# Transformer decoder block with quantised self-attention, cross-attention and routed low-rank experts

A Trainium2 kernel in Tile, and a series of changes to it. Each change is traced through the code, then its result is given.

The first phase sums weight magnitudes over 32 lane chunks into `sums`, derives the scales in `wscale`, and rounds the weights to ternary BF16 in `wqkv` and `wo`. For each of four batches it normalises and quantises the tokens, projects and rotates queries and keys, runs grouped attention with `score_max` one step ahead of `attend`, and stores the residual to `x1d`. The second phase reads `x1d` and runs masked cross-attention over 64 context tokens with block-diagonal keys in `diag`, then a top-1 routed low-rank expert layer. TensorE writes PSUM, VectorE and ScalarE evacuate it, and gpsimd does elementwise work and stores. The framework derives all semaphores and slot releases from the recorded reads and writes of each tile.

## The inputs

The reference program's inputs, by name, type and shape:

~~~text
x: float32 [4, 512, 1024]
ctx_4096: float32 [4, 64, 1024]
mask_SxS2_bk0: bool [512, 64]
L0_attn_ln_w: float32 [1024]
L0_attn_ln_b: float32 [1024]
L0_attn_Wq: float32 [1024, 1024]
L0_attn_Wk: float32 [256, 1024]
L0_attn_Wv: float32 [256, 1024]
L0_attn_Wo: float32 [1024, 1024]
L0_xattn_w_q: float32 [1024, 1024]
L0_xattn_w_k: float32 [256, 1024]
L0_xattn_w_v: float32 [256, 1024]
L0_xattn_w_out: float32 [1024, 1024]
L0_ffn_route_w: float32 [8, 1024]
L0_ffn_A: float32 [8, 16, 1024]
L0_ffn_Bw: float32 [8, 1024, 16]
~~~

## The kernel

This version passes the check below.

~~~python
from contextlib import ExitStack
import concourse.bass as bass
import concourse.tile as tile
from concourse import mybir
from concourse.masks import make_identity
from concourse._compat import with_exitstack
F32 = mybir.dt.float32
BF16 = mybir.dt.bfloat16
U8 = mybir.dt.uint8
AF = mybir.ActivationFunctionType
ALU = mybir.AluOpType
AX = mybir.AxisListType
PSUM = bass.MemoryType.PSUM
DRAM = bass.MemoryType.DRAM
P = 128
B, S, D = 4, 512, 1024
S2 = 64
NH, NG, R, DH = 32, 8, 4, 32
NE, RANK = 8, 16
KC = D // P
TT = S // P
KV = NG * DH
LN_EPS = 1e-5
SM_SCALE = DH**-0.5
NLANE, NLANE_KV, LCHUNK = D * D // 16, D * KV // 16, 2048
MAGIC = 12582912.0
F32_MAX = 3.4028234663852886e38
KW = DH + 1
KROW = NG * KW + 64 - KW
QROW = D + DH
def _spread(steps, n):
    return [steps[len(steps) * i // n : len(steps) * (i + 1) // n] for i in range(n)]
@with_exitstack
def decoder_block(ctx: ExitStack, tc: tile.TileContext, x, ctxT, mask, ln_w, ln_b, lanes_qo, lanes_kv, wqkvT, woT,
                  w_qT, w_kvT, w_outT, arT, bwT, rope, out):
    nc = tc.nc
    const = ctx.enter_context(tc.tile_pool(name="const", bufs=1))
    small = ctx.enter_context(tc.tile_pool(name="small", bufs=3))
    dram = ctx.enter_context(tc.tile_pool(name="dram", bufs=1, space=DRAM))
    x1d = [dram.tile([S, D], F32, tag=f"x1d{b}", name=f"x1d{b}") for b in range(B)]
    ident = const.tile([P, P], F32, name="ident")
    make_identity(nc, ident)
    identb = const.tile([P, P], BF16, name="identb")
    nc.vector.tensor_copy(identb, ident)
    def rsqrt_eps(o, var, n):
        t = small.tile([P, n], F32, tag=f"rs_t{n}", name="rs_t")
        nc.vector.tensor_scalar(t, var, LN_EPS, None, ALU.add)
        s = small.tile([P, n], F32, tag=f"rs_s{n}", name="rs_s")
        nc.scalar.activation(s, t, AF.Sqrt)
        r = small.tile([P, n], F32, tag=f"rs_r{n}", name="rs_r")
        nc.vector.reciprocal(r, s)
        a = small.tile([P, n], F32, tag=f"rs_a{n}", name="rs_a")
        nc.vector.tensor_tensor(a, r, r, ALU.mult)
        nc.vector.tensor_tensor(a, a, t, ALU.mult)
        nc.vector.tensor_scalar(a, a, -0.5, 1.5, ALU.mult, ALU.add)
        nc.vector.tensor_tensor(o, r, a, ALU.mult)
    def mean_var(mv, t, xt):
        st = small.tile([P, 2, 6], F32, tag="bnst", name="bnst")
        for h in range(2):
            nc.vector.bn_stats(st[:, h, :], xt[:, h * 512 : (h + 1) * 512])
        nc.vector.bn_aggr(mv[:, t, :], st.rearrange("p a b -> p (a b)"))
    with ExitStack() as one:
        wpool = one.enter_context(tc.tile_pool(name="w1", bufs=1))
        wqkv = wpool.tile([P, KC, D + 2 * KV], BF16, name="wqkv")
        wo = wpool.tile([P, KC, D], BF16, name="wo")
        wscale = wpool.tile([P, 8], F32, name="wscale")
        wdeq = wscale[:, 4:8]
        g_bc = wpool.tile([P, D], F32, name="g_bc")
        b_bc = wpool.tile([P, D], F32, name="b_bc")
        rope_sb = wpool.tile([P, TT, 2 * DH], F32, name="rope_sb")
        nc.sync.dma_start(out=rope_sb, in_=rope.rearrange("(t p) d -> p t d", p=P))
        nc.sync.dma_start(out=g_bc, in_=ln_w.partition_broadcast(P))
        nc.sync.dma_start(out=b_bc, in_=ln_b.partition_broadcast(P))
        state = []
        for s in range(2):
            q_tok = wpool.tile([P, TT, QROW], F32, name=f"q_tok{s}")
            k_tok = wpool.tile([P, TT, KROW], F32, name=f"k_tok{s}")
            v_tok = wpool.tile([P, TT, KROW], F32, name=f"v_tok{s}")
            nc.gpsimd.memset(q_tok[:, :, D:], 0.0)
            for t in (k_tok, v_tok):
                nc.gpsimd.memset(t[:, :, NG * KW :], 0.0)
                heads = t[:, :, : NG * KW].rearrange("p t (g c) -> p t g c", c=KW)
                for tt in range(TT):
                    nc.gpsimd.memset(heads[:, tt, :, DH:], 1.0)
            state.append((q_tok, k_tok, v_tok))
        xp = one.enter_context(tc.tile_pool(name="xp", bufs=2 * TT))
        yp = one.enter_context(tc.tile_pool(name="yp", bufs=3))
        xqp = one.enter_context(tc.tile_pool(name="xqp", bufs=2))
        xqtp = one.enter_context(tc.tile_pool(name="xqtp", bufs=TT + 1))
        bp = one.enter_context(tc.tile_pool(name="bp", bufs=2))
        csp = one.enter_context(tc.tile_pool(name="csp", bufs=2))
        ps_sc = one.enter_context(tc.tile_pool(name="ps_sc", bufs=2, space=PSUM))
        ps_pv = one.enter_context(tc.tile_pool(name="ps_pv", bufs=1, space=PSUM))
        ps_mm = one.enter_context(tc.tile_pool(name="ps_mm", bufs=3, space=PSUM))
        xs = {}
        def quantise(src, deq):
            amax = small.tile([P, 1], F32, tag="amax", name="amax")
            nc.vector.tensor_reduce(amax, src, AX.X, ALU.max, apply_absolute_value=True)
            nc.vector.tensor_scalar(amax, amax, 1e-5, None, ALU.max)
            sc = small.tile([P, 1], F32, tag="qsc", name="qsc")
            nc.vector.reciprocal(sc, amax)
            nc.vector.tensor_scalar(sc, sc, 127.0, None, ALU.mult)
            nc.vector.reciprocal(deq, sc)
            yq = yp.tile([P, D], F32, tag="y", name="yq")
            nc.vector.tensor_scalar(yq, src, sc, MAGIC, ALU.mult, ALU.add)
            xq = xqp.tile([P, D], BF16, name="xq")
            nc.vector.tensor_scalar(xq, yq, MAGIC, 127.0, ALU.subtract, ALU.min)
            pt = ps_mm.tile([P, KC, P], BF16, tag="mm", name="pt")
            for kc in range(KC):
                nc.tensor.transpose(pt[:, kc, :], xq[:, kc * P : (kc + 1) * P], identb)
            xqT = xqtp.tile([P, KC, P], BF16, name="xqT")
            nc.scalar.copy(xqT, pt)
            return xqT
        def prepare(b):
            q_tok, k_tok, v_tok = state[b % 2]
            env = {}
            def load():
                mv = bp.tile([P, TT, 2], F32, name="mv")
                xs[b] = []
                for tt in range(TT):
                    xt = xp.tile([P, D], F32, name="xt")
                    nc.sync.dma_start(out=xt, in_=x[b, tt * P : (tt + 1) * P, :])
                    xs[b].append(xt)
                for tt in range(TT):
                    mean_var(mv, tt, xs[b][tt])
                var = mv[:, :, 1]
                r1 = bp.tile([P, TT], F32, name="r1")
                rsqrt_eps(r1, var, TT)
                v2 = bp.tile([P, TT], F32, name="v2")
                nc.vector.tensor_tensor(v2, r1, r1, ALU.mult)
                nc.vector.tensor_tensor(v2, v2, var, ALU.mult)
                r = bp.tile([P, TT], F32, name="r")
                rsqrt_eps(r, v2, TT)
                nc.vector.tensor_tensor(r, r, r1, ALU.mult)
                env.update(mv=mv, r=r)
            def norm(tt):
                y = yp.tile([P, D], F32, tag="y", name="y")
                nc.vector.tensor_scalar(
                    y, xs[b][tt], env["mv"][:, tt, 0:1], env["r"][:, tt : tt + 1], ALU.subtract, ALU.mult
                )
                nc.gpsimd.tensor_tensor(y, y, g_bc, ALU.mult)
                nc.gpsimd.tensor_tensor(y, y, b_bc, ALU.add)
                if tt == 0:
                    env["deq"] = bp.tile([P, TT], F32, name="deq_x")
                env[tt] = quantise(y, env["deq"][:, tt : tt + 1])
            def scales(tt):
                sc = small.tile([P, 3], F32, tag="sc3", name="sc3")
                nc.vector.tensor_scalar(sc, wdeq[:, 0:3], env["deq"][:, tt : tt + 1], None, ALU.mult)
                csq = csp.tile([P, 2 * DH], F32, name="csq")
                nc.vector.tensor_scalar(csq, rope_sb[:, tt, :], sc[:, 0:1], SM_SCALE, ALU.mult, ALU.mult)
                csk = csp.tile([P, 2 * DH], F32, name="csk")
                nc.vector.tensor_scalar(csk, rope_sb[:, tt, :], sc[:, 1:2], None, ALU.mult)
                env[tt, "sc"] = (sc, csq, csk)
            def project(tt, c0):
                ps = ps_mm.tile([P, 512], F32, tag="mm", name="ps_qkv")
                for kc in range(KC):
                    nc.tensor.matmul(
                        ps, lhsT=env[tt][:, kc, :], rhs=wqkv[:, kc, c0 : c0 + 512],
                        start=(kc == 0), stop=(kc == KC - 1),
                    )
                return ps
            def rotate(dst, src, cs, n):
                h2 = DH // 2
                t = yp.tile([P, 2, n, DH], F32, tag="y", name="rot")
                nc.vector.tensor_tensor(
                    t[:, 0], src, cs[:, None, 0:DH].to_broadcast([P, n, DH]), ALU.mult
                )
                nc.vector.tensor_tensor(
                    t[:, 1, :, 0:h2], src[:, :, h2:DH],
                    cs[:, None, DH : DH + h2].to_broadcast([P, n, h2]), ALU.mult,
                )
                nc.vector.tensor_tensor(
                    t[:, 1, :, h2:DH], src[:, :, 0:h2],
                    cs[:, None, DH + h2 : 2 * DH].to_broadcast([P, n, h2]), ALU.mult,
                )
                nc.gpsimd.tensor_tensor(dst, t[:, 0], t[:, 1], ALU.add)
            def queries(tt):
                scales(tt)
                sc, csq, csk = env[tt, "sc"]
                for j in range(2):
                    ps = project(tt, j * 512)
                    rotate(
                        q_tok[:, tt, j * 512 : (j + 1) * 512].rearrange("p (h d) -> p h d", d=DH),
                        ps.rearrange("p (h d) -> p h d", d=DH), csq, NH // 2,
                    )
            def keys(tt):
                sc, csq, csk = env[tt, "sc"]
                ps = project(tt, D)
                kv = ps.rearrange("p (a g d) -> p a g d", a=2, d=DH)
                own = lambda t: t[:, tt, : NG * KW].rearrange("p (g c) -> p g c", c=KW)[:, :, 0:DH]
                rotate(own(k_tok), kv[:, 0], csk, NG)
                nc.scalar.activation(own(v_tok), kv[:, 1], AF.Copy, scale=sc[:, 2:3])
            norms = [lambda tt=tt: norm(tt) for tt in range(TT)]
            rest = []
            for tt in range(TT):
                rest += [lambda tt=tt: queries(tt), lambda tt=tt: keys(tt)]
            return [load] + norms, rest
        def score_max(b, g):
            q_tok, k_tok, _ = state[b % 2]
            pk = ps_mm.tile([P, S], F32, tag="mm", name="pk")
            for tt in range(TT):
                nc.tensor.transpose(
                    pk[0:64, tt * P : (tt + 1) * P], k_tok[:, tt, g * KW : g * KW + 64], ident
                )
            kA = kap.tile([P, S], F32, name="kA")
            nc.scalar.copy(kA[0:64, :], pk[0:64, :])
            nc.vector.tensor_copy(kA[64:128, :], pk[0:64, :])
            qA = qap.tile([P, 2, S], F32, name="qA")
            for e in range(2):
                pq = ps_mm.tile([P, S], F32, tag="mm", name="pq")
                for tt in range(TT):
                    c0 = g * P + e * DH
                    nc.tensor.transpose(pq[:, tt * P : (tt + 1) * P], q_tok[:, tt, c0 : c0 + P], ident)
                (nc.scalar.copy if e else nc.vector.tensor_copy)(qA[:, e, :], pq)
            mx = small.tile([P, TT, R], F32, tag="mx", name="mx")
            for e in range(2):
                for tt in range(TT):
                    sc = ps_sc.tile([P, 2, S], F32, tag="sc", name="sc1")
                    for j in range(2):
                        nc.tensor.matmul(
                            sc[:, j, :], lhsT=qA[64 * j : 64 * j + DH, e, tt * P : (tt + 1) * P],
                            rhs=kA[64 * j : 64 * j + DH, :], start=True, stop=True,
                        )
                    nc.vector.tensor_reduce(mx[:, tt, 2 * e : 2 * e + 2], sc, AX.X, ALU.max, negate=True)
            pm = ps_mm.tile([P, S], F32, tag="mm", name="pm")
            for tt in range(TT):
                nc.tensor.transpose(pm[0:R, tt * P : (tt + 1) * P], mx[:, tt, :], ident)
            nm = nmp.tile([R, S], F32, name="nm")
            nc.scalar.copy(nm, pm[0:R, :])
            for e in range(2):
                for j in range(2):
                    h = 2 * e + j
                    nc.sync.dma_start(
                        out=qA[64 * j + DH : 64 * j + DH + 1, e, :], in_=nm[h : h + 1, :]
                    )
            return qA, kA
        def attend(b, g, qA, kA):
            q_tok, _, v_tok = state[b % 2]
            o_view = q_tok[:, :, 0:D].rearrange("p t (g j e d) -> p g e t j d", g=NG, j=2, e=2)
            for e in range(2):
                pv = ps_pv.tile([P, S], F32, tag="pv", name="pv")
                for kt in range(TT):
                    sc = ps_sc.tile([P, 2, S], F32, tag="sc", name="sc2")
                    for j in range(2):
                        nc.tensor.matmul(
                            sc[:, j, :], lhsT=kA[64 * j : 64 * j + KW, kt * P : (kt + 1) * P],
                            rhs=qA[64 * j : 64 * j + KW, e, :], start=True, stop=True,
                        )
                    pT = ptp.tile([P, 2, S], F32, name="pT")
                    nc.scalar.activation(pT, sc, AF.Exp)
                    for j in range(2):
                        nc.tensor.matmul(
                            pv[64 * j : 64 * j + 64, :], lhsT=v_tok[:, kt, g * KW : g * KW + 64],
                            rhs=pT[:, j, :], start=(kt == 0), stop=(kt == TT - 1),
                        )
                oT = otp.tile([P, S], F32, name="oT")
                nc.vector.tensor_copy(oT, pv)
                po = ps_mm.tile([P, TT, 2, 64], F32, tag="mm", name="po")
                for tt in range(TT):
                    nc.tensor.transpose(
                        po[:, tt].rearrange("p j c -> p (j c)"), oT[:, tt * P : (tt + 1) * P], ident
                    )
                rden = small.tile([P, TT, 2], F32, tag="rden", name="rden")
                nc.vector.reciprocal(rden, po[:, :, :, DH])
                nc.vector.tensor_tensor(
                    o_view[:, g, e], po[:, :, :, 0:DH],
                    rden[:, :, :, None].to_broadcast([P, TT, 2, DH]), ALU.mult,
                )
        def output(b):
            q_tok = state[b % 2][0]
            def step(tt):
                deq = small.tile([P, 1], F32, tag="deq", name="deq")
                oqT = quantise(q_tok[:, tt, 0:D], deq)
                so = small.tile([P, 1], F32, tag="so", name="so")
                nc.vector.tensor_tensor(so, deq, wdeq[:, 3:4], ALU.mult)
                xt = xs[b][tt]
                for j in range(2):
                    ps = ps_mm.tile([P, 512], F32, tag="mm", name="ps_o")
                    for kc in range(KC):
                        nc.tensor.matmul(
                            ps, lhsT=oqT[:, kc, :], rhs=wo[:, kc, j * 512 : (j + 1) * 512],
                            start=(kc == 0), stop=(kc == KC - 1),
                        )
                    half = xt[:, j * 512 : (j + 1) * 512]
                    nc.vector.scalar_tensor_tensor(half, ps, so, half, ALU.mult, ALU.add)
                nc.gpsimd.dma_start(out=x1d[b][tt * P : (tt + 1) * P, :], in_=xt)
            return [lambda tt=tt: step(tt) for tt in range(TT)]
        early, late = prepare(0)
        with tc.tile_pool(name="raw", bufs=2) as raw, tc.tile_pool(name="lanes", bufs=3) as lanes:
            acc = None
            for c in range(NLANE // LCHUNK):
                rows = 64 if c < NLANE_KV // LCHUNK else 32
                cut = slice(c * LCHUNK, (c + 1) * LCHUNK)
                t = lanes.tile([64, LCHUNK], F32, name="lane")
                nc.sync.dma_start(out=t[0:32, :], in_=lanes_qo[:, cut])
                if rows == 64:
                    nc.sync.dma_start(out=t[32:64, :], in_=lanes_kv[:, cut])
                nc.scalar.activation(t[0:rows, :], t[0:rows, :], AF.Abs)
                if acc is None:
                    sums = wpool.tile([64, NLANE // LCHUNK], F32, name="sums")
                nc.vector.tensor_scalar(
                    t[0:rows, :], t[0:rows, :], 1.0, 0.0 if acc is None else acc[0:rows, :],
                    ALU.mult, ALU.add, accum_out=sums[0:rows, c : c + 1],
                )
                acc = sums[:, c : c + 1]
                if c % 4 == 1 and early:
                    early.pop(0)()
            for step in early:
                step()
            last = wpool.tile([64, 1], F32, name="last")
            nc.vector.tensor_copy(last[0:32, :], acc[0:32, :])
            nc.vector.tensor_copy(last[32:64, :], sums[32:64, NLANE_KV // LCHUNK - 1 : NLANE_KV // LCHUNK])
            pl = ps_mm.tile([1, 64], F32, tag="mm", name="pl")
            nc.tensor.transpose(pl, last, ident[0:64, 0:64])
            row = wpool.tile([1, 4, 2, 2, 2, 2], F32, name="row")
            nc.vector.tensor_copy(row.rearrange("o w a b c d -> o (w a b c d)"), pl)
            s1 = wpool.tile([1, 4, 2, 2, 2], F32, name="s1")
            nc.vector.tensor_tensor(
                s1.rearrange("o w a c d -> o (w a) (c d)"),
                row[:, :, :, 0].rearrange("o w a c d -> o (w a) (c d)"),
                row[:, :, :, 1].rearrange("o w a c d -> o (w a) (c d)"), ALU.add,
            )
            s2 = wpool.tile([1, 4, 2, 2], F32, name="s2")
            nc.vector.tensor_tensor(s2, s1[:, :, 0], s1[:, :, 1], ALU.add)
            s3 = wpool.tile([1, 4, 2], F32, name="s3")
            nc.vector.tensor_tensor(s3, s2[:, :, :, 0], s2[:, :, :, 1], ALU.add)
            s4 = wpool.tile([1, 4], F32, name="s4")
            nc.vector.tensor_tensor(s4, s3[:, :, 0], s3[:, :, 1], ALU.add)
            nc.vector.tensor_scalar(s4[:, 0:2], s4[:, 0:2], 1.0 / (D * D), 1e-5, ALU.mult, ALU.max)
            nc.vector.tensor_scalar(s4[:, 2:4], s4[:, 2:4], 1.0 / (D * KV), 1e-5, ALU.mult, ALU.max)
            sd = wpool.tile([1, 2, 4], F32, name="sd")
            for i, w in enumerate((0, 2, 3, 1)):
                nc.vector.reciprocal(sd[:, 0, i : i + 1], s4[:, w : w + 1])
            nc.vector.reciprocal(sd[:, 1, :], sd[:, 0, :])
            nc.gpsimd.partition_broadcast(wscale, sd.rearrange("o a w -> o (a w)"))
            cuts = [(wqkvT, 0, D, wqkv, 0), (wqkvT, D, KV, wqkv, 1), (wqkvT, D + KV, KV, wqkv, 2), (woT, 0, D, wo, 3)]
            for src, c0, n, dst, i in cuts:
                view = src[:, c0 : c0 + n].rearrange("(kc p) o -> p kc o", p=P)
                step = 2 * D // n
                for kc in range(0, KC, step):
                    w = raw.tile([P, step, n], F32, tag="raw", name="w")
                    nc.scalar.dma_start(out=w, in_=view[:, kc : kc + step, :])
                    nc.vector.tensor_scalar(w, w, wscale[:, i : i + 1], 1.0, ALU.mult, ALU.min)
                    nc.vector.tensor_scalar(w, w, -1.0, MAGIC, ALU.max, ALU.add)
                    nc.vector.tensor_scalar(
                        dst[:, kc : kc + step, c0 : c0 + n], w, MAGIC, None, ALU.subtract
                    )
        qap = one.enter_context(tc.tile_pool(name="qap", bufs=2))
        kap = one.enter_context(tc.tile_pool(name="kap", bufs=2))
        ptp = one.enter_context(tc.tile_pool(name="ptp", bufs=3))
        otp = one.enter_context(tc.tile_pool(name="otp", bufs=2))
        nmp = one.enter_context(tc.tile_pool(name="nmp", bufs=2))
        for step in late:
            step()
        ahead = score_max(0, 0)
        todo = []
        for i in range(B * NG):
            b, g = divmod(i, NG)
            if g == 0:
                todo = _spread((output(b - 1) if b else []) + (sum(prepare(b + 1), []) if b + 1 < B else []), NG - 1)
            now = ahead
            if i + 1 < B * NG:
                ahead = score_max((i + 1) // NG, (i + 1) % NG)
            if g < NG - 1:
                for step in todo[g]:
                    step()
            attend(b, g, *now)
        for step in output(B - 1):
            step()
    with ExitStack() as two:
        wpool = two.enter_context(tc.tile_pool(name="w2", bufs=1))
        k2T = wpool.tile([P, 2, B * S2], F32, name="k2T")
        v2 = wpool.tile([P, B, NG, 2 * DH], F32, name="v2")
        m_sb = wpool.tile([P, TT, S2], F32, name="m_sb")
        m_off = wpool.tile([P, TT, S2], F32, name="m_off")
        first = wpool.tile([P, NE], F32, name="first")
        wq2 = wpool.tile([P, KC, D], F32, name="wq2")
        wout = wpool.tile([P, KC, D], F32, name="wout")
        ar = wpool.tile([P, KC, P + NE], F32, name="ar")
        bw = wpool.tile([P, D], F32, name="bw")
        diag = [wpool.tile([P, R * S2], F32, name=f"diag{s}") for s in range(2)]
        with tc.tile_pool(name="w2raw", bufs=1) as raw, tc.tile_pool(
            name="w2ps", bufs=2, space=PSUM
        ) as wps:
            cT = raw.tile([P, KC, B * S2], F32, name="cT")
            nc.sync.dma_start(out=cT, in_=ctxT.rearrange("(kc p) t -> p kc t", p=P))
            wkv2 = raw.tile([P, KC, 2 * KV], F32, name="wkv2")
            nc.sync.dma_start(out=wkv2, in_=w_kvT.rearrange("(kc p) o -> p kc o", p=P))
            m8 = raw.tile([P, TT, S2], U8, name="m8")
            nc.sync.dma_start(out=m8, in_=mask.rearrange("(t p) k -> p t k", p=P))
            for kc in range(0, KC, 2):
                nc.sync.dma_start(
                    out=wq2[:, kc : kc + 2, :],
                    in_=w_qT.rearrange("(kc p) o -> p kc o", p=P)[:, kc : kc + 2, :],
                )
            nc.vector.tensor_copy(m_sb, m8)
            nc.vector.tensor_scalar(m_off, m_sb, 1.0, F32_MAX, ALU.subtract, ALU.mult)
            for e in range(NE):
                nc.gpsimd.memset(first[:, e : e + 1], float(NE - e))
            for t in diag:
                nc.gpsimd.memset(t, 0.0)
            nc.gpsimd.memset(v2, 0.0)
            for ft in range(2):
                ps = wps.tile([P, B * S2], F32, name="ps_k2")
                for kc in range(KC):
                    nc.tensor.matmul(
                        ps, lhsT=wkv2[:, kc, ft * P : (ft + 1) * P], rhs=cT[:, kc, :],
                        start=(kc == 0), stop=(kc == KC - 1),
                    )
                nc.scalar.copy(k2T[:, ft, :], ps)
            for b in range(B):
                ps = wps.tile([P, KV], F32, name="ps_v2")
                for kc in range(KC):
                    nc.tensor.matmul(
                        ps[0:S2, :], lhsT=cT[:, kc, b * S2 : (b + 1) * S2], rhs=wkv2[:, kc, KV:],
                        start=(kc == 0), stop=(kc == KC - 1),
                    )
                vv = ps[0:S2, :].rearrange("p (g d) -> p g d", d=DH)
                nc.scalar.copy(v2[0:S2, b, :, 0:DH], vv)
                nc.vector.tensor_copy(v2[S2:P, b, :, DH:], vv)
        for kc in range(0, KC, 2):
            nc.sync.dma_start(
                out=wout[:, kc : kc + 2, :],
                in_=w_outT.rearrange("(kc p) o -> p kc o", p=P)[:, kc : kc + 2, :],
            )
        nc.sync.dma_start(out=ar, in_=arT.rearrange("(kc p) o -> p kc o", p=P))
        nc.sync.dma_start(out=bw, in_=bwT)
        xp = two.enter_context(tc.tile_pool(name="xp2", bufs=2 * TT))
        yp = two.enter_context(tc.tile_pool(name="yp2", bufs=2))
        bp = two.enter_context(tc.tile_pool(name="bp2", bufs=2))
        h2p = two.enter_context(tc.tile_pool(name="h2p", bufs=2))
        o2p = two.enter_context(tc.tile_pool(name="o2p", bufs=1))
        h3p = two.enter_context(tc.tile_pool(name="h3p", bufs=1))
        q2p = two.enter_context(tc.tile_pool(name="q2p", bufs=2))
        sp = two.enter_context(tc.tile_pool(name="sp", bufs=3))
        pp = two.enter_context(tc.tile_pool(name="pp", bufs=2))
        p2p = two.enter_context(tc.tile_pool(name="p2p", bufs=2))
        lp = two.enter_context(tc.tile_pool(name="lp", bufs=1))
        ps_mm = two.enter_context(tc.tile_pool(name="ps_mm2", bufs=3, space=PSUM))
        ps_sc = two.enter_context(tc.tile_pool(name="ps_sc2", bufs=2, space=PSUM))
        ps_tr = two.enter_context(tc.tile_pool(name="ps_tr2", bufs=2, space=PSUM))
        ps_o = two.enter_context(tc.tile_pool(name="ps_o2", bufs=1, space=PSUM))
        xs, h2s, o2s = {}, {}, {}
        def norm_transposed(dst, xt, mean, r):
            y = yp.tile([P, D], F32, tag="y", name="y2")
            nc.vector.tensor_scalar(y, xt, mean, r, ALU.subtract, ALU.mult)
            for h in range(2):
                ps = ps_tr.tile([P, KC // 2, P], F32, tag="tr", name="ps_t")
                for k in range(KC // 2):
                    kc = h * (KC // 2) + k
                    nc.tensor.transpose(ps[:, k, :], y[:, kc * P : (kc + 1) * P], ident)
                (nc.scalar.copy if h else nc.vector.tensor_copy)(
                    dst[:, h * (KC // 2) : (h + 1) * (KC // 2), :], ps
                )
        def prepare2(b):
            env = {}
            def load():
                mv = bp.tile([P, TT, 2], F32, name="mv2")
                xs[b] = []
                for tt in range(TT):
                    xt = xp.tile([P, D], F32, name="xt2")
                    nc.sync.dma_start(out=xt, in_=x1d[b][tt * P : (tt + 1) * P, :])
                    xs[b].append(xt)
                for tt in range(TT):
                    mean_var(mv, tt, xs[b][tt])
                r = bp.tile([P, TT], F32, name="r2")
                rsqrt_eps(r, mv[:, :, 1], TT)
                h2s[b] = h2p.tile([P, KC, S], F32, name="h2T")
                env.update(mv=mv, r=r)
            def norm(tt):
                norm_transposed(
                    h2s[b][:, :, tt * P : (tt + 1) * P], xs[b][tt],
                    env["mv"][:, tt, 0:1], env["r"][:, tt : tt + 1],
                )
            return [load] + [lambda tt=tt: norm(tt) for tt in range(TT)]
        def scores2(b, g):
            ps = ps_mm.tile([P, S], F32, tag="mm", name="ps_q2")
            for kc in range(KC):
                nc.tensor.matmul(
                    ps, lhsT=wq2[:, kc, g * P : (g + 1) * P], rhs=h2s[b][:, kc, :],
                    start=(kc == 0), stop=(kc == KC - 1),
                )
            q2 = q2p.tile([P, S], F32, name="q2")
            nc.scalar.mul(q2, ps, SM_SCALE)
            kd = diag[(b * NG + g) % len(diag)]
            g4 = g % R
            for r in range(R):
                nc.gpsimd.tensor_copy(
                    kd[DH * r : DH * (r + 1), r * S2 : (r + 1) * S2],
                    k2T[DH * g4 : DH * (g4 + 1), g // R, b * S2 : (b + 1) * S2],
                )
            p = pp.tile([P, TT, R, S2], F32, name="p")
            for h in range(TT // 2):
                t2 = slice(2 * h, 2 * h + 2)
                sc = ps_sc.tile([P, 2, R, S2], F32, tag="sc", name="sc3")
                for k in range(2):
                    tt = 2 * h + k
                    nc.tensor.matmul(
                        sc[:, k].rearrange("p r k -> p (r k)"), lhsT=q2[:, tt * P : (tt + 1) * P],
                        rhs=kd, start=True, stop=True,
                    )
                wide = lambda t: t[:, t2, None, :].to_broadcast([P, 2, R, S2])
                s = sp.tile([P, 2, R, S2], F32, name="s")
                nc.vector.tensor_tensor(s, sc, wide(m_sb), ALU.mult)
                nc.gpsimd.tensor_tensor(s, s, wide(m_off), ALU.add)
                mx = small.tile([P, 2, R], F32, tag="mx2", name="mx2")
                nc.vector.tensor_reduce(mx, s, AX.X, ALU.max)
                nc.vector.tensor_tensor(s, s, mx[:, :, :, None].to_broadcast([P, 2, R, S2]), ALU.subtract)
                nc.scalar.activation(s, s, AF.Exp)
                den = small.tile([P, 2, R], F32, tag="den2", name="den2")
                nc.vector.tensor_reduce(den, s, AX.X, ALU.add)
                nc.vector.reciprocal(den, den)
                nc.gpsimd.tensor_tensor(
                    p[:, t2], s, den[:, :, :, None].to_broadcast([P, 2, R, S2]), ALU.mult
                )
            return p
        def attend2(b, g, p):
            if g == 0:
                o2s[b] = o2p.tile([P, KC, S], F32, name="o2T")
            po = ps_o.tile([P, S], F32, tag="o", name="po2")
            for h in range(2):
                ps = ps_tr.tile([P, S], F32, tag="tr", name="ps_p")
                for tt in range(TT):
                    nc.tensor.transpose(
                        ps[:, tt * P : (tt + 1) * P],
                        p[:, tt, 2 * h : 2 * h + 2].rearrange("p r k -> p (r k)"), ident,
                    )
                pT = p2p.tile([P, S], F32, name="pT2")
                (nc.scalar.copy if h else nc.vector.tensor_copy)(pT, ps)
                nc.tensor.matmul(
                    po[64 * h : 64 * h + 64, :], lhsT=v2[:, b, g, :], rhs=pT, start=True, stop=True
                )
            nc.scalar.copy(o2s[b][:, g, :], po)
        def output2(b):
            env = {}
            def residual(tt):
                if tt == 0:
                    env["mv"] = bp.tile([P, TT, 2], F32, name="mv3")
                xt = xs[b][tt]
                for j in range(2):
                    ps = ps_mm.tile([P, 512], F32, tag="mm", name="ps_o2")
                    for kc in range(KC):
                        nc.tensor.matmul(
                            ps, lhsT=o2s[b][:, kc, tt * P : (tt + 1) * P],
                            rhs=wout[:, kc, j * 512 : (j + 1) * 512],
                            start=(kc == 0), stop=(kc == KC - 1),
                        )
                    half = xt[:, j * 512 : (j + 1) * 512]
                    nc.vector.tensor_tensor(half, ps, half, ALU.add)
                mean_var(env["mv"], tt, xt)
            def scale():
                env["r"] = bp.tile([P, TT], F32, name="r3")
                rsqrt_eps(env["r"], env["mv"][:, :, 1], TT)
                env["hl"] = lp.tile([P, TT, P + NE], F32, name="hl")
            def down(tt):
                h3 = h3p.tile([P, KC, P], F32, name="h3T")
                norm_transposed(h3, xs[b][tt], env["mv"][:, tt, 0:1], env["r"][:, tt : tt + 1])
                ps = ps_mm.tile([P, P + NE], F32, tag="mm", name="ps_a")
                for kc in range(KC):
                    nc.tensor.matmul(
                        ps, lhsT=h3[:, kc, :], rhs=ar[:, kc, :], start=(kc == 0), stop=(kc == KC - 1)
                    )
                nc.scalar.copy(env["hl"][:, tt, :], ps)
            def route():
                hl = env["hl"]
                lg = hl[:, :, P:]
                top = small.tile([P, TT], F32, tag="top", name="top")
                nc.vector.tensor_reduce(top, lg, AX.X, ALU.max)
                wide = lambda t: t[:, :, None].to_broadcast([P, TT, NE])
                oh = small.tile([P, TT, NE], F32, tag="oh", name="oh")
                nc.vector.tensor_tensor(oh, lg, wide(top), ALU.is_equal)
                nc.vector.tensor_tensor(
                    oh, oh, first[:, None, :].to_broadcast([P, TT, NE]), ALU.mult
                )
                best = small.tile([P, TT], F32, tag="best", name="best")
                nc.vector.tensor_reduce(best, oh, AX.X, ALU.max)
                nc.vector.tensor_tensor(oh, oh, wide(best), ALU.is_equal)
                nc.vector.tensor_tensor(oh, oh, wide(top), ALU.mult)
                ps = ps_tr.tile([P, S], F32, tag="tr", name="ps_w")
                for tt in range(TT):
                    h = hl[:, tt, 0:P].rearrange("p (e r) -> p e r", e=NE)
                    nc.vector.tensor_tensor(
                        h, h, oh[:, tt, :, None].to_broadcast([P, NE, RANK]), ALU.mult
                    )
                    nc.tensor.transpose(ps[:, tt * P : (tt + 1) * P], hl[:, tt, 0:P], ident)
                env["whT"] = lp.tile([P, S], F32, name="whT")
                nc.scalar.copy(env["whT"], ps)
            def up(tt):
                xt = xs[b][tt]
                for j in range(2):
                    ps = ps_mm.tile([P, 512], F32, tag="mm", name="ps_b")
                    nc.tensor.matmul(
                        ps, lhsT=env["whT"][:, tt * P : (tt + 1) * P], rhs=bw[:, j * 512 : (j + 1) * 512],
                        start=True, stop=True,
                    )
                    half = xt[:, j * 512 : (j + 1) * 512]
                    nc.vector.tensor_tensor(half, ps, half, ALU.add)
                nc.gpsimd.dma_start(out=out[b, tt * P : (tt + 1) * P, :], in_=xt)
            each = lambda f: [lambda tt=tt: f(tt) for tt in range(TT)]
            return each(residual) + [scale] + each(down) + [route] + each(up)
        for step in prepare2(0):
            step()
        ahead = scores2(0, 0)
        for i in range(B * NG):
            b, g = divmod(i, NG)
            if g == 0:
                todo = _spread((output2(b - 1) if b else []) + (prepare2(b + 1) if b + 1 < B else []), NG - 1)
            now = ahead
            if i + 1 < B * NG:
                ahead = scores2((i + 1) // NG, (i + 1) % NG)
            if g < NG - 1:
                for step in todo[g]:
                    step()
            attend2(b, g, now)
        for step in output2(B - 1):
            step()
def _rope_table():
    import numpy as np
    inv = (np.float32(1.0) / np.float32(10000.0) ** (np.arange(0, DH, 2, dtype=np.float32) / np.float32(DH)))
    f = np.arange(S, dtype=np.float32)[:, None] * inv.astype(np.float32)[None, :]
    c, s = np.cos(f), np.sin(f)
    return np.ascontiguousarray(np.concatenate([c, c, -s, s], axis=1).astype(np.float32))
def kernel(**inputs):
    import numpy as np
    import concourse.bacc as bacc
    from concourse.bass_utils import run_bass_kernel_spmd
    a = {k: np.asarray(v) for k, v in inputs.items()}
    arrays = {
        "x": a["x"],
        "ctxT": a["ctx_4096"].reshape(B * S2, D).T,
        "mask": a["mask_SxS2_bk0"],
        "ln_w": a["L0_attn_ln_w"],
        "ln_b": a["L0_attn_ln_b"],
        "lanes_qo": np.concatenate([a[k].reshape(-1, 16).T for k in ("L0_attn_Wq", "L0_attn_Wo")], axis=0),
        "lanes_kv": np.concatenate([a[k].reshape(-1, 16).T for k in ("L0_attn_Wk", "L0_attn_Wv")], axis=0),
        "wqkvT": np.concatenate([a["L0_attn_Wq"], a["L0_attn_Wk"], a["L0_attn_Wv"]], axis=0).T,
        "woT": a["L0_attn_Wo"].T,
        "w_qT": a["L0_xattn_w_q"].T,
        "w_kvT": np.concatenate([a["L0_xattn_w_k"], a["L0_xattn_w_v"]], axis=0).T,
        "w_outT": a["L0_xattn_w_out"].T,
        "arT": np.concatenate([a["L0_ffn_A"].reshape(NE * RANK, D), a["L0_ffn_route_w"]], axis=0).T,
        "bwT": a["L0_ffn_Bw"].transpose(0, 2, 1).reshape(NE * RANK, D),
        "rope": _rope_table(),
    }
    nc = bacc.Bacc("TRN2", target_bir_lowering=False, num_devices=1)
    given, args = {}, []
    for name, v in arrays.items():
        v = np.ascontiguousarray(v)
        given[f"in_{name}"] = v
        args.append(nc.dram_tensor(f"in_{name}", v.shape, mybir.dt.from_np(v.dtype), kind="ExternalInput").ap())
    args.append(nc.dram_tensor("out_0", (B, S, D), F32, kind="ExternalOutput").ap())
    with tile.TileContext(nc) as tc:
        decoder_block(tc, *args)
    r = run_bass_kernel_spmd(nc, [given], core_ids=[0])
    return r.results[0]["out_0"]
~~~

## The check

Each version is built for the chip and then run in the instruction-level simulator with its race detector on. The run must end, and the outputs must be finite and agree with the reference within bounds. A version can fail by a data race (a PSUM bank conflict among them), a semaphore race, a deadlock, NaN or inf, wrong values, a read of memory that it has not written, or a refusal by the build. The simulator fills memory that was never written with NaN and refuses most reads of bytes that still belong to an earlier tile. Tile gives a tile its slot at its first write; tiles of one tag take their slots in the order in which the code first writes them, while other ready work may be reordered; a deadlock over slots is found when the kernel is built.

## Change 1, to the kernel above

~~~diff
--- before.py
+++ after.py
@@ -22,6 +22,7 @@
 KV = NG * DH
 LN_EPS = 1e-5
 SM_SCALE = DH**-0.5
+RAW_BUFS = 3
 NLANE, NLANE_KV, LCHUNK = D * D // 16, D * KV // 16, 2048
 MAGIC = 12582912.0
 F32_MAX = 3.4028234663852886e38
@@ -102,9 +103,10 @@
             nc.vector.tensor_scalar(sc, sc, 127.0, None, ALU.mult)
             nc.vector.reciprocal(deq, sc)
             yq = yp.tile([P, D], F32, tag="y", name="yq")
-            nc.vector.tensor_scalar(yq, src, sc, MAGIC, ALU.mult, ALU.add)
+            nc.vector.tensor_scalar(yq, src, sc, -128.0, ALU.mult, ALU.max)
+            nc.vector.tensor_scalar(yq, yq, 127.0, MAGIC, ALU.min, ALU.add)
             xq = xqp.tile([P, D], BF16, name="xq")
-            nc.vector.tensor_scalar(xq, yq, MAGIC, 127.0, ALU.subtract, ALU.min)
+            nc.vector.tensor_scalar(xq, yq, MAGIC, None, ALU.subtract)
             pt = ps_mm.tile([P, KC, P], BF16, tag="mm", name="pt")
             for kc in range(KC):
                 nc.tensor.transpose(pt[:, kc, :], xq[:, kc * P : (kc + 1) * P], identb)
@@ -286,7 +288,22 @@
                 nc.gpsimd.dma_start(out=x1d[b][tt * P : (tt + 1) * P, :], in_=xt)
             return [lambda tt=tt: step(tt) for tt in range(TT)]
         early, late = prepare(0)
-        with tc.tile_pool(name="raw", bufs=2) as raw, tc.tile_pool(name="lanes", bufs=3) as lanes:
+        with tc.tile_pool(name="raw", bufs=RAW_BUFS) as raw, tc.tile_pool(
+            name="lanes", bufs=2
+        ) as lanes:
+            pieces = []
+            for src, c0, n, dst, i in (
+                (wqkvT, 0, D, wqkv, 0), (wqkvT, D, KV, wqkv, 1), (wqkvT, D + KV, KV, wqkv, 2), (woT, 0, D, wo, 3),
+            ):
+                step = 2 * D // n
+                pieces += [(src, c0, n, dst, i, kc, step) for kc in range(0, KC, step)]
+            def load_piece(k):
+                src, c0, n, _, _, kc, step = pieces[k]
+                w = raw.tile([P, step, n], F32, tag="raw", name="w")
+                view = src[:, c0 : c0 + n].rearrange("(kc p) o -> p kc o", p=P)
+                nc.sync.dma_start(out=w, in_=view[:, kc : kc + step, :])
+                return w
+            raws = []
             acc = None
             for c in range(NLANE // LCHUNK):
                 rows = 64 if c < NLANE_KV // LCHUNK else 32
@@ -485,7 +502,7 @@
             kd = diag[(b * NG + g) % len(diag)]
             g4 = g % R
             for r in range(R):
-                nc.gpsimd.tensor_copy(
+                (nc.scalar.copy if r % 2 else nc.vector.tensor_copy)(
                     kd[DH * r : DH * (r + 1), r * S2 : (r + 1) * S2],
                     k2T[DH * g4 : DH * (g4 + 1), g // R, b * S2 : (b + 1) * S2],
                 )
~~~

The change clamps in `quantise` before the `MAGIC` addition, resizes the `raw` and `lanes` pools, defines `pieces`, `load_piece` and `raws`, and moves the `kd` block copies from gpsimd to the scalar and vector engines. Two things are to be checked: whether `xq` still holds the reference's rounded, clamped integers, and whether each `kd` block lands on its own partitions after earlier matmuls have read that `diag` buffer.

`amax` is the row's largest magnitude, at least 1e-5, and `sc` is 127 over it, so `src` times `sc` lies within about ±127. The first line bounds it below by -128; the second bounds it above by 127 and adds `MAGIC`, 1.5 × 2^23. That sum lies between 2^23 and 2^24, where fp32 values are 1 apart, so the addition rounds to an integer. Both bounds are integers, so clamping first gives the same integers. The subtraction is exact, and magnitudes up to 128 fit BF16's eight significant bits. `raw` and `lanes` take 24 + 16 KiB, the same 40 as 16 + 24 before.

Each `kd` copy moves 32 partitions from start `DH * g4` to start `DH * r`; each operand carries its own start partition. Step i writes `diag[i % 2]`, last read by the four `rhs=kd` matmuls of step i-2. Those reads are recorded, so the copies on both engines wait for them, and the next four matmuls wait for all four copies. Off-diagonal zeros from `nc.gpsimd.memset(t, 0.0)` are never overwritten.

Verdict: it passes the check.

Result: the version passed the check.

## Change 2, to the kernel above

~~~diff
--- before.py
+++ after.py
@@ -69,8 +69,41 @@
         b_bc = wpool.tile([P, D], F32, name="b_bc")
         rope_sb = wpool.tile([P, TT, 2 * DH], F32, name="rope_sb")
         nc.sync.dma_start(out=rope_sb, in_=rope.rearrange("(t p) d -> p t d", p=P))
-        nc.sync.dma_start(out=g_bc, in_=ln_w.partition_broadcast(P))
-        nc.sync.dma_start(out=b_bc, in_=ln_b.partition_broadcast(P))
+        with tc.tile_pool(name="wraw", bufs=1) as raw, tc.tile_pool(
+            name="wps", bufs=2, space=PSUM
+        ) as wps:
+            ones = raw.tile([P, P], F32, name="ones")
+            nc.vector.memset(ones, 1.0)
+            cuts = [(wqkvT, 0, D, wqkv), (wqkvT, D, KV, wqkv), (wqkvT, D + KV, KV, wqkv), (woT, 0, D, wo)]
+            for i, (src, c0, n, dst) in enumerate(cuts):
+                w = raw.tile([P, KC, n], F32, name=f"wraw{i}")
+                view = src[:, c0 : c0 + n].rearrange("(kc p) o -> p kc o", p=P)
+                for kc in range(0, KC, 2):
+                    nc.sync.dma_start(out=w[:, kc : kc + 2, :], in_=view[:, kc : kc + 2, :])
+                part = small.tile([P, KC], F32, tag="wpart", name="wpart")
+                for kc in range(0, KC, 2):
+                    nc.vector.tensor_reduce(
+                        part[:, kc : kc + 2], w[:, kc : kc + 2, :], AX.X, ALU.add, apply_absolute_value=True
+                    )
+                col = small.tile([P, 1], F32, tag="wcol", name="wcol")
+                nc.vector.tensor_reduce(col, part, AX.X, ALU.add)
+                tot = wps.tile([P, 1], F32, name="tot")
+                nc.tensor.matmul(tot, lhsT=ones, rhs=col, start=True, stop=True)
+                mean = small.tile([P, 1], F32, tag="wmean", name="wmean")
+                nc.vector.tensor_scalar(mean, tot, 1.0 / (D * n), 1e-5, ALU.mult, ALU.max)
+                scale = small.tile([P, 1], F32, tag="wscale", name="wscale")
+                nc.vector.reciprocal(scale, mean)
+                nc.vector.reciprocal(wdeq[:, i : i + 1], scale)
+                for kc in range(0, KC, 2):
+                    wk = w[:, kc : kc + 2, :]
+                    nc.vector.tensor_scalar(wk, wk, scale, 1.0, ALU.mult, ALU.min)
+                    nc.vector.tensor_scalar(wk, wk, -1.0, MAGIC, ALU.max, ALU.add)
+                    nc.vector.tensor_scalar(
+                        dst[:, kc : kc + 2, (c0 if dst is wqkv else 0) : (c0 if dst is wqkv else 0) + n],
+                        wk, MAGIC, None, ALU.subtract,
+                    )
+            nc.sync.dma_start(out=g_bc, in_=ln_w.partition_broadcast(P))
+            nc.sync.dma_start(out=b_bc, in_=ln_b.partition_broadcast(P))
         state = []
         for s in range(2):
             q_tok = wpool.tile([P, TT, QROW], F32, name=f"q_tok{s}")
~~~

The change adds a block that loads all weights, computes their mean magnitudes with a ones matmul, and writes `wdeq`, `wqkv` and `wo` before the existing lane-sum block runs. Two things are to be checked: whether `wqkv`, `wo` and `wdeq` hold matching final values when `project`, `scales` and `output` read them, and whether `wraw` and `wps` fit and are released before later tiles take their space.

The new block writes `wdeq`, `wqkv` and `wo`. The later block's `partition_broadcast` rewrites all eight `wscale` columns, `wdeq` among them, and its `cuts` loop rewrites columns 0 to 1535 of `wqkv` and all of `wo`. Between the two, the only batch steps are the `early` ones, and `load`, `norm` and the lane sums read none of the three. `project`, `scales` and `output` are traced after the second write, so weights and scales both come from the lane sums.

`wraw` holds 32 + 8 + 8 + 32 KiB and 0.5 for `ones`, 80.5 in all. `w1`, `small` and `const` take about 104, so 185 of the roughly 208 KiB usable, by the Trainium skill's page "SBUF — State Buffer". The four new `small` tags add 12 slots of 32 bytes, which leaves the fuller second phase just under 208.

`wps` takes two banks and closes before `ps_sc`, `ps_pv` and `ps_mm` open with 4 + 1 + 3. `xp` and its successors reuse the `wraw` bytes, and their first writes wait for releases that depend on every `wraw` access.

Verdict: it passes the check.

Result: the version passed the check.

## Change 3, to the kernel above

~~~diff
--- before.py
+++ after.py
@@ -286,7 +286,7 @@
                 nc.gpsimd.dma_start(out=x1d[b][tt * P : (tt + 1) * P, :], in_=xt)
             return [lambda tt=tt: step(tt) for tt in range(TT)]
         early, late = prepare(0)
-        with tc.tile_pool(name="raw", bufs=2) as raw, tc.tile_pool(name="lanes", bufs=3) as lanes:
+        with tc.tile_pool(name="raw", bufs=3) as raw, tc.tile_pool(name="lanes", bufs=3) as lanes:
             acc = None
             for c in range(NLANE // LCHUNK):
                 rows = 64 if c < NLANE_KV // LCHUNK else 32
~~~

The change raises the `raw` pool from two buffers to three and leaves the `lanes` pool at three. Two things are to be checked: whether the third `raw` slot fits in each SBUF partition beside `lanes`, `wpool`, `xp` and the other open pools, and whether each `w` tile's load waits for the last read of the tile that held its slot.

Open at this line are, in KiB per partition: `wqkv` 24, `wo` 16, `g_bc` and `b_bc` 8, `rope_sb` 1, and two sets of `q_tok`, `k_tok` and `v_tok` at 16.5 + 4.6 + 4.6 each, 51.4 together. `xp` holds eight 4 KiB slots, 32; `yp` 12, `xqp` 4, `xqtp` 10, `csp` 1, `ident` and `identb` 0.75. The sum is 160.2. A `raw` tile has `step * n` = 2048 fp32 values, 8 KiB, so three slots bring it to 184.2.

The Trainium skill's page "SBUF — State Buffer" leaves about 208 KiB usable per partition. That is at most 23.8 for `lanes`, before `small`, `bp` and the little `wpool` tiles such as `sums` and `row` are taken off. `lanes` needs three slots of `LCHUNK` fp32 values, 3 × 8 = 24 KiB, and finds no room.

The `w` loads are ordered properly: a fourth `w` takes a slot only after the first one's `MAGIC` subtraction has read it. That order is never reached, because the pool cannot be placed when the kernel is built.

Verdict: the build refuses it.

Result: the version was refused by the build.

~~~text
ValueError: Not enough space for pool "lanes" with 24 kb per partition, max_allocated=0 in MemoryType.SB. There was 20.5 kb per partition left
  Pool allocated at kernel.py:289
  line 653, in kernel: decoder_block(tc, *args)
~~~

## Change 4, on top of change 1

~~~diff
--- before.py
+++ after.py
@@ -322,6 +322,8 @@
                 acc = sums[:, c : c + 1]
                 if c % 4 == 1 and early:
                     early.pop(0)()
+                if c > 4 and len(raws) < RAW_BUFS:
+                    raws.append(load_piece(len(raws)))
             for step in early:
                 step()
             last = wpool.tile([64, 1], F32, name="last")
@@ -350,18 +352,13 @@
                 nc.vector.reciprocal(sd[:, 0, i : i + 1], s4[:, w : w + 1])
             nc.vector.reciprocal(sd[:, 1, :], sd[:, 0, :])
             nc.gpsimd.partition_broadcast(wscale, sd.rearrange("o a w -> o (a w)"))
-            cuts = [(wqkvT, 0, D, wqkv, 0), (wqkvT, D, KV, wqkv, 1), (wqkvT, D + KV, KV, wqkv, 2), (woT, 0, D, wo, 3)]
-            for src, c0, n, dst, i in cuts:
-                view = src[:, c0 : c0 + n].rearrange("(kc p) o -> p kc o", p=P)
-                step = 2 * D // n
-                for kc in range(0, KC, step):
-                    w = raw.tile([P, step, n], F32, tag="raw", name="w")
-                    nc.scalar.dma_start(out=w, in_=view[:, kc : kc + step, :])
-                    nc.vector.tensor_scalar(w, w, wscale[:, i : i + 1], 1.0, ALU.mult, ALU.min)
-                    nc.vector.tensor_scalar(w, w, -1.0, MAGIC, ALU.max, ALU.add)
-                    nc.vector.tensor_scalar(
-                        dst[:, kc : kc + step, c0 : c0 + n], w, MAGIC, None, ALU.subtract
-                    )
+            for k, (_, c0, n, dst, i, kc, step) in enumerate(pieces):
+                w = raws.pop(0)
+                nc.vector.tensor_scalar(w, w, wscale[:, i : i + 1], 1.0, ALU.mult, ALU.min)
+                nc.vector.tensor_scalar(w, w, -1.0, MAGIC, ALU.max, ALU.add)
+                nc.vector.tensor_scalar(dst[:, kc : kc + step, c0 : c0 + n], w, MAGIC, None, ALU.subtract)
+                if k + RAW_BUFS < len(pieces):
+                    raws.append(load_piece(k + RAW_BUFS))
         qap = one.enter_context(tc.tile_pool(name="qap", bufs=2))
         kap = one.enter_context(tc.tile_pool(name="kap", bufs=2))
         ptp = one.enter_context(tc.tile_pool(name="ptp", bufs=3))
~~~

The change loads the first `RAW_BUFS` weight pieces during the lane loop, then quantises pieces in order from `raws`, issuing a further `load_piece` after each of the first seven. Two things are to be checked: whether each `w` popped from `raws` is the piece whose `dst`, `kc` and `c0` are used, and whether each `load_piece(k + RAW_BUFS)` can take its `raw` slot only after piece `k` is last read.

`pieces` has ten entries: four for the query columns, one each for keys and values, four for `woT`. The test `if c > 4 and len(raws) < RAW_BUFS:` appends pieces 0, 1 and 2 at `c` = 5, 6 and 7. Turn `k` pops the front and, while `k` + 3 is below 10, appends piece `k` + 3 at the back. The front at turn `k` is therefore piece `k`, the entry that supplies `dst`, `kc`, `c0` and `i`. With seven later loads, 3 to 9, the list empties exactly at turn 9.

`raw` has three 8 KiB slots, and the first three loads find them free. The DMA that first writes piece `k` + 3 needs piece `k`'s slot, whose release depends on all of that piece's accesses, ending with the `ALU.subtract` into `dst` traced just before. Piece `k` itself needs only its own load and `wscale`. `wscale` needs the lane sums, and a lane load needs only the `lanes` slot of two chunks earlier. No wait leads back to a later piece.

Verdict: it passes the check.

Result: the version passed the check.

## Change 5, to the kernel above

~~~diff
--- before.py
+++ after.py
@@ -286,7 +286,7 @@
                 nc.gpsimd.dma_start(out=x1d[b][tt * P : (tt + 1) * P, :], in_=xt)
             return [lambda tt=tt: step(tt) for tt in range(TT)]
         early, late = prepare(0)
-        with tc.tile_pool(name="raw", bufs=2) as raw, tc.tile_pool(name="lanes", bufs=3) as lanes:
+        with tc.tile_pool(name="raw", bufs=3) as raw, tc.tile_pool(name="lanes", bufs=3) as lanes:
             acc = None
             for c in range(NLANE // LCHUNK):
                 rows = 64 if c < NLANE_KV // LCHUNK else 32
@@ -295,7 +295,6 @@
                 nc.sync.dma_start(out=t[0:32, :], in_=lanes_qo[:, cut])
                 if rows == 64:
                     nc.sync.dma_start(out=t[32:64, :], in_=lanes_kv[:, cut])
-                nc.scalar.activation(t[0:rows, :], t[0:rows, :], AF.Abs)
                 if acc is None:
                     sums = wpool.tile([64, NLANE // LCHUNK], F32, name="sums")
                 nc.vector.tensor_scalar(
~~~

The change raises the `raw` pool from two buffers to three and removes the `AF.Abs` activation ahead of the lane-sum `tensor_scalar`. Two things are to be checked: whether the values accumulated into `sums` are the weight magnitudes that the scales require, and whether the three `raw` slots fit in each SBUF partition beside `lanes`, `wpool` and the other open pools.

The host builds `lanes_qo` and `lanes_kv` from plain `reshape(-1, 16).T`, so the lanes carry signed weights; the quantiser's own `-1.0` bound expects negative ones. The remaining `tensor_scalar` multiplies by 1.0 and adds, so `sums` would collect signed totals in which weights cancel, and `s4` would not hold mean magnitudes. That fault spoils values only when the kernel runs.

In KiB per partition, `wqkv`, `wo`, `g_bc`, `b_bc` and `rope_sb` take 49, and the six `q_tok`, `k_tok` and `v_tok` tiles 51.4. `xp`, `yp`, `xqp`, `xqtp` and `csp` take 32 + 12 + 4 + 10 + 1, the identities 0.75: 160.2. Three `raw` slots of 2048 fp32 values add 24, making 184.2. Of the roughly 208 usable, by the Trainium skill's page "SBUF — State Buffer", at most 23.8 is left, and `small` and `bp` shrink that further.

`lanes` asks for 3 × 8 = 24 and cannot be placed. Pools are placed while the kernel is built, so this fault is met before any lane is summed.

Verdict: the build refuses it.

Result: the version was refused by the build.

~~~text
ValueError: Not enough space for pool "lanes" with 24 kb per partition, max_allocated=0 in MemoryType.SB. There was 20.5 kb per partition left
  Pool allocated at kernel.py:289
  line 652, in kernel: decoder_block(tc, *args)
~~~
